# A change to a kernel

A Trainium2 kernel in Tile. Each change is traced through the code before it is run; then its result is given, and at the end why.

## The inputs

From the reference program:

~~~python
kernel_name = 'mk_adj_resnorm_d4_adj_64_5ca39a'
~~~

The reference program's inputs, by name, type and shape:

~~~text
x: float32 [8, 2048, 64]
adj: float32 [2048, 2048]
L0_gnn_embedding: float32 [2048, 16]
L0_gnn_weight: float32 [16, 3, 64, 64]
L0_gnn_bias: float32 [16, 64]
L1_gnn_H: float32 [2048, 64]
L1_gnn_W: float32 [64, 64]
L1_gnn_W_ind: float32 [64, 64]
L1_gnn_a_node: float32 [64]
L1_gnn_a_gn: float32 [64]
L1_gnn_a_ge: float32 [64]
L1_gnn_fcW: float32 [64, 128]
L1_gnn_fcb: float32 [128]
L1_gnn_av: float32 [128]
L2_gnn_weight_self: float32 [64, 64]
L2_gnn_weight_neighbor: float32 [64, 64]
L2_gnn_bias: float32 [64]
L3_gnn_W: float32 [64, 64]
~~~

## The kernel

This version passes the check below. Parts that the changes do not touch are left out, as marked.

~~~python
from contextlib import ExitStack, contextmanager
from functools import partial
import concourse.bass as bass
from concourse import mybir
import concourse.tile as tile
from concourse.masks import make_identity
from concourse._compat import with_exitstack
F32 = mybir.dt.float32
F32R = mybir.dt.float32r
AF = mybir.ActivationFunctionType
ALU = mybir.AluOpType
AX = mybir.AxisListType
PSUM = bass.MemoryType.PSUM
DRAM = bass.MemoryType.DRAM
B, N, C, E, D, K, J = 8, 2048, 64, 64, 16, 3, 128
P = 128
NT = N // P
NQ, QW = 4, 512
NP = B // 2
BC = B * C
# ... lines 21 to 26 left out
    def __init__(self, tiles, per=1):
        self.tiles, self.per = tiles, per
# ... lines 29 to 68 left out
):
# ... lines 70 to 83 left out
    cols_of = {
# ... lines 85 to 97 left out
    def layernorm(ln, r, dst, name, swap=False, mhalf=None):
# ... lines 99 to 104 left out
        sq = ln([P, BC], "sq", f"sq_{name}")
        nc.scalar.activation(sq, r, AF.Square, scale=C ** -0.5)
        var = ln([P, B], "var", f"var_{name}")
        nc.vector.tensor_reduce(var, b_view(sq), AX.X, ALU.add)
        rstd = ln([P, B], "rstd", f"rstd_{name}")
# ... lines 110 to 164 left out
    def program_order():
        traced = nc.cur_bb.bb.instructions
        before = traced[-1]
        yield
        start = next(k for k in reversed(range(len(traced))) if traced[k] is before) + 1
        last = ordered
# ... lines 171 to 198 left out
    def lists_flag(box, tot, pm, w, an, avc):
# ... lines 200 to 202 left out
        part = box[:, NT:2 * NT + E + 3]
# ... lines 204 to 216 left out
        sq = part[0:C, NT + E + 2:NT + E + 3]
# ... lines 218 to 223 left out
        nc.tensor.matmul(tot, ones, part, start=True, stop=True)
# ... lines 225 to 369 left out
    def first_product(own, pre, rawp, mskp, y_hi, y_lo, prepare, after, bias_in, midway, own_masks):
        x_hi, x_lo = buffer(own, 0, "x_hi"), buffer(own, 1, "x_lo")
        with tc.tile_pool(name="acc0", bufs=7, space=PSUM) as ps_acc, tc.tile_pool(
            name="sm0", bufs=1, space=PSUM
        ) as ps_s:
# ... lines 375 to 390 left out
            def node_bias(step):
                et, emb_sb, bn_all, rest = bias_in
                if step == 0:
                    tr = ps_acc.tile([P, 2, P], F32, tag="acc", name="tr_et")
# ... lines 395 to 404 left out
                    bp = ps_acc.tile([P, NT // 2, C], F32, tag="acc", name=f"bp_{half}")
# ... lines 406 to 451 left out
            with program_order():
                warm = [ps_acc.tile([P, P], F32, tag="acc", name=f"warm_{k}") for k in range(2)]
# ... lines 454 to 458 left out
                for n, (q, i, kk, h) in enumerate(pieces):
                    begin(n + 2)
                    if i + h == 0:
                        accs[q] = [
                            ps_acc.tile([P, BC], F32, tag="acc", name=f"y1p_{4 * q + jj}")
# ... lines 464 to 472 left out
                    for t in range(2):
                        mt = 4 * kk + 2 * h + t
# ... lines 475 to 486 left out
                    if (i, h) == (3, 1):
                        for jj in range(4):
                            j = 4 * q + jj
                            s = cols_of["s1"][:, j:j + 1]
                            nc.scalar.activation(r_(y_hi[:, j, :]), accs[q][jj], AF.Copy, scale=s)
                            nc.vector.scalar_tensor_tensor(
                                r_(y_lo[:, j, :]), accs[q][jj], s, y_hi[:, j, :],
                                op0=ALU.mult, op1=ALU.subtract,
                            )
                for _ in steps:
                    pass
                nc.vector.tensor_scalar(cols_of["s2"], cols_of["s1"], 2.0, None, op0=ALU.mult)
                tr = ps_acc.tile([P, NP, P], F32, tag="acc", name="try1_0")
                for pr in range(NP):
                    for part in (y_hi, y_lo):
                        nc.tensor.matmul(
                            tr[:, pr, :], r_(part[:, 0, pr * P:(pr + 1) * P]), r_(ident_r),
                            start=part is y_hi, stop=part is y_lo,
                        )
                y1T = own.tile([P, NP, P], F32, tag="b0_6", name="y1T_0")
                nc.scalar.copy(y1T, tr)
                acc = ps_acc.tile([P, BC], F32, tag="acc", name="y2p_0")
                for mt in range(NT):
                    for part in (y_hi, y_lo):
                        nc.tensor.matmul(
                            acc, r_(own_masks[mt // 8][:, mt % 8, :]), r_(part[:, mt, :]),
                            start=mt == 0 and part is y_hi, stop=mt == NT - 1 and part is y_lo,
                        )
                y2 = own.tile([P, BC], F32, tag="b0_10", name="y2_0")
                nc.scalar.activation(y2, acc, AF.Copy, scale=cols_of["s2"][:, 0:1])
        return {"y1": y1T, "y2n": y2}
    @with_exitstack
    def layer1(
        stack, own, wts, fcw_sb, fcb_sb, av_sb, fcg_sb, vecs, rden, hgr, aggp, agg_st, h_sb,
        i_hi, i_lo, mask_tile, times_mask, w2_sb, bias2_sb, ps_acc, early,
    ):
        l1 = stack.enter_context(tc.tile_pool(name="fl1", bufs=1))
        S = l1.tile([P, NT, P], F32, tag="S", name="S")
        NE = 4
        agg1, nagg = (
            l1.tile([P, BC], F32, tag=f"agg{i}", name=f"agg_{i}") for i in range(2)
        )
        minus1 = l1.tile([P, 1], F32, tag="minus1", name="minus1")
        nc.gpsimd.memset(minus1, -1.0)
        mhalf = l1.tile([P, B], F32, tag="mhalf", name="mhalf")
        nc.gpsimd.memset(mhalf, -0.5)
# ... lines 533 to 538 stand in the diff
                cols = slice(q * QW, (q + 1) * QW)
                nc.sync.dma_start(pT[:, cols], lists["pT"][q])
                nc.sync.dma_start(S[:, 4 * q:4 * q + 4, :], lists["S"][q])
            stage1 = ExitStack()
            ps_tr, ps_mm = (
                stage1.enter_context(tc.tile_pool(name=n, bufs=k, space=PSUM))
                for n, k in (("ftr", 1), ("fmm", 1))
            )
            with program_order():
# ... lines 548 to 551 left out
                low = slice(64, P)
                def parts(dst, full):
                    nc.vector.tensor_copy(r_(dst), full)
                    nc.vector.tensor_tensor(r_(dst[low]), full[low], dst[low], ALU.subtract)
# ... lines 556 to 569 stand in the diff
                    nc.tensor.matmul(fc[:, h, :], fcw_sb[rs], heT[rs], start=True, stop=True)
                th = fa.tile([P, 2, QW], F32, tag="the", name="the", bufs=1)
                nc.scalar.activation(th, fc, AF.Tanh, bias=fcg_sb)
                nc.vector.scalar_tensor_tensor(
                    b_view(he), b_view(agg), -1.0,
                    vecs[:, 2, :].unsqueeze(1).to_broadcast([P, B, C]), op0=ALU.add, op1=ALU.mult,
                )
                nc.vector.tensor_reduce(sums[:, 0, :], b_view(he), AX.X, ALU.add)
# ... lines 578 to 590 stand in the diff
                ese2 = fa.tile([P, 2, B], F32, tag="ese2", name="ese2", bufs=1)
                nc.vector.tensor_copy(r_(ese2[:, 0, :]), ese)
                nc.vector.tensor_tensor(r_(ese2[:, 1, :]), ese, ese2[:, 0, :], ALU.subtract)
# ... lines 594 to 600 left out
                def reciprocals(rec, low, lo, hi):
                    nc.vector.tensor_tensor(rec, rec, low, ALU.add)
                    nc.vector.tensor_scalar(rec, rec, TINY, None, op0=ALU.max)
                    nc.vector.reciprocal(hgr[:, lo:hi, 1, :], rec)
                dn = ps_tr.tile([P, NT, 2, B], F32, tag="tr", name="dnp")
                weight_sums(dn, 0, NE)
                nc.vector.tensor_copy(sums[:, 1, :], ese)
                parts(ext, sums)
                rec = fa.tile([P, NE, B], F32, tag="rec", name="rec", bufs=1)
                nc.scalar.copy(rec, dn[:, 0:NE, 0, :])
                reciprocals(rec, dn[:, 0:NE, 1, :], 0, NE)
                dn2 = ps_mm.tile([P, NT - NE, 2, B], F32, tag="mm", name="dnp2")
                weight_sums(dn2, NE, NT)
                nc.scalar.copy(late[0], dn2)
            stage1.close()
# ... lines 616 to 628 stand in the diff
            own.tile([P, BC], F32, tag=f"b1_{t}", name=f"x2_{t}") for t in range(NT)
        ])
        ps_g = stack.enter_context(tc.tile_pool(name="fg", bufs=1, space=PSUM))
        ps_m = stack.enter_context(tc.tile_pool(name="fm", bufs=2, space=PSUM))
        ps_s = stack.enter_context(tc.tile_pool(name="fs", bufs=1, space=PSUM))
        ps_fc = stack.enter_context(tc.tile_pool(name="ff", bufs=1, space=PSUM))
        extv = ext.rearrange("p k b -> p (k b)")
        def units(j, dst):
            ahead = j < 2
            t, gps, ds, ezs = {}, [None, None], [None, None], [None, None]
            def sx():
                oh = l1.tile([P, 4, P], F32, tag="oh", name=f"oh_{j}", bufs=4)
# ... lines 641 to 653 left out
            def copy_ST():
                t["ST"] = small("ST", f"ST_{j}", (P, P), 3)
                nc.scalar.copy(t["ST"], t["sm"][:, 0:P])
            def gates():
# ... lines 658 to 668 left out
            def tau():
                gate = t["gate"]
                nc.scalar.activation(gate, gate, AF.Tanh, scale=0.5)
                sig = small("sig", f"sig_{j}", (P, 4, B))
                nc.scalar.activation(sig, gate, AF.Copy, bias=0.5, scale=0.5)
                rest = small("rest", f"rest_{j}", (P, 4, B))
# ... lines 675 to 704 left out
            def lessen(i):
                n = 2 - i
                v = by_b(gps[i][:, 0:n])
                nc.vector.tensor_tensor(v, v, per_b(t["rest"], 2 * i, n), ALU.mult)
# ... lines 709 to 712 left out
            def dp():
                t["dp"] = ps_m.tile([P, BC], F32, tag="m", name=f"dp_{j}")
                nc.tensor.matmul(t["dp"], S[:, j, :], h_sb[:, j, :], start=True, stop=False)
                nc.tensor.matmul(t["dp"], r_(t["oh"][:, 3, :]), r_(nagg), start=False, stop=True)
            def t3():
                for b in range(B):
                    bc = slice(b * C, (b + 1) * C)
                    nc.scalar.activation(
                        ds[1][:, 1, bc], t["dp"][:, bc], AF.Copy, scale=t["sig"][:, 3, b:b + 1]
# ... lines 722 to 731 left out
            def add0():
                t["g"] = row("g", f"g_{j}")
# ... lines 734 to 737 left out
            def red():
                t["mv"] = ps_m.tile([P, BC], F32, tag="m", name=f"red_{j}")
                nc.tensor.matmul(t["mv"], t["ST"], ezs[1][:, 1], start=True, stop=True)
# ... lines 741 to 743 left out
            steps = dict(
                sx=sx, ST=copy_ST, gates=gates, tau=tau, dp=dp, t3=t3, a0=add0, ga=add1, red=red, g=g
            )
            for i in range(2):
                for name, f in (
                    ("ch", gated), ("gp", gather), ("m", lessen), ("z", mix), ("exp", exp),
                    ("e", elu), ("w", weight),
# ... lines 751 to 780 stand in the diff
            nc.gpsimd.tensor_tensor(r, g, xr, ALU.add)
            yield "xg"
            th = wts.tile([P, 2, BC], F32, tag="pm", name=f"th_{j}")
            fcs = []
            for i, src in enumerate((g, ind)):
# ... lines 786 to 793 left out
                if i == 1:
                    nc.scalar.activation(th, fcs[0], AF.Tanh, bias=fcg_sb)
                    yield "th0"
                fc = ps_fc.tile([P, 2, BC], F32, tag="fc", name=f"fc_{j}_{i}")
                for h in range(2):
                    rs = slice(h * 64, (h + 1) * 64)
                    nc.tensor.matmul(fc[:, h, :], fcw_sb[rs], sT[rs], start=True, stop=True)
                fcs.append(fc)
                yield f"fc{i}"
            nc.scalar.activation(fc, fc, AF.Tanh, bias=fcb_sb)
            yield "th1"
            nc.vector.tensor_tensor(th, fc, th, ALU.subtract)
            yield "sub"
            df = ps_s.tile([P, QW], F32, tag="sm", name=f"df_{j}")
            for half in range(2):
                for h in range(2):
                    k = 2 * half + h
                    nc.tensor.matmul(
                        df[32 * k:32 * k + 32, 0:2 * P], av32,
# ... lines 813 to 815 left out
            yield "df"
            rows = small("rows", f"rows_{j}", (P, 2 * P), 1)
            nc.scalar.activation(rows, df[:, 0:2 * P], AF.Tanh, scale=0.5)
            yield "rw"
            for l in range(2):
                transpose(df[:, (2 + l) * P:(3 + l) * P], rows[:, l * P:(l + 1) * P])
            yield "rt"
            sw = small("sw", f"sw_{j}")
            nc.scalar.copy(
                sw.rearrange("p (f l h) -> p l f h", l=2, h=2),
                df[:, 2 * P:4 * P]
                .rearrange("p (l f h e) -> p l f h e", l=2, f=2, h=2)[:, :, :, :, 0],
            )
            yield "sw"
            nc.vector.scalar_tensor_tensor(
                b_view(dlt), bcast(sw), 1.0, b_view(dlt), op0=ALU.add, op1=ALU.mult
            )
            yield "mult"
            nc.vector.scalar_tensor_tensor(r, dlt, 0.5, r, op0=ALU.mult, op1=ALU.add)
# ... lines 835 to 841 left out
            yield "centre"
            sq = row("sq", f"sq_{j}")
            nc.scalar.activation(sq, r, AF.Square, scale=C ** -0.5)
            yield "sq"
            var = small("var", f"var_{j}")
            nc.vector.tensor_reduce(var, b_view(sq), AX.X, ALU.add)
            yield "var"
            nc.gpsimd.tensor_scalar(var, var, EPS, None, op0=ALU.add)
            rstd = small("rstd", f"rstd_{j}")
            nc.gpsimd.tensor_tensor(rstd, var, mhalf, ALU.pow)
            yield "rstd"
            for b in range(B):
                bc = slice(b * C, (b + 1) * C)
                nc.scalar.activation(x2[:, j, bc], r[:, bc], AF.Copy, scale=rstd[:, b:b + 1])
            yield "x2"
        xT_of = {}
        def features2(j):
            tr = ps_m.tile([P, BC], F32, tag="m", name=f"tr2_{j}")
            for pr in range(NP):
                pc = slice(pr * P, (pr + 1) * P)
                transpose(tr[:, pc], x2[:, j, pc])
            xT_of[j] = small("sT", f"xT2_{j}", (P, BC))
# ... lines 864 to 870 stand in the diff
                for h in range(2):
                    rs = slice(h * 64, (h + 1) * 64)
                    nc.tensor.matmul(
# ... lines 874 to 877 left out
                return t[:, j, :].rearrange("p (r h c) -> p h r c", h=2, c=C)
            nc.scalar.copy(r_(by_half(i_hi)), mm[:, :, :, 0:C])
            nc.vector.tensor_tensor(by_half(x2), mm[:, :, :, C:2 * C], by_half(x2), ALU.add)
# ... lines 881 to 902 stand in the diff
                if 0 <= j < NT:
                    if who is unit:
                        who[j].pop(what)()
                        continue
# ... lines 907 to 949 stand in the diff
            m = own.tile([P, 4, P], F32, tag=f"b0_{home}", name=f"mp_{name}_{q}")
            nc.sync.dma_start(m, masks[j][:, 4 * q:4 * q + 4, :])
            parts.append(m)
        return Parts(parts)
    def layer0(
        own, l0s, rawp, mskp, ps_acc, ps_tr, ps_p, w_sb, emb_sb, bn_all, bad, deg, y_hi, y_lo,
        layer1s, load_weights, score_weights, late_weights, begun, l0, opening,
    ):
        h_sb, wb, vecs, av_sb, pm, es, hgr, aggp, rden, early = layer1s
        (raws, msk), terms, resid, norm, srow = begun, {}, {}, {}, {}
        x1s, xTs, hss, mds, scs, isplit, mms, tr15, dens = {}, {}, {}, {}, {}, {}, {}, [], {}
        homes = {"xT": (0, 1, 2), "xs": (3,), "ihi": (4,), "hs": (5,), "hsf": (15,), "y1T": (6, 7), "r": (8, 9),
                 "y2": (10,), "y2T": (11, 12), "cs": (13, 14)}
        turn = {"y1T": 0, "y2": 0}
        def tile(tag, name, shape=(P, BC), bufs=2):
            if tag in ("srow", "mhalf"):
                return l0.tile(list(shape), F32, tag=tag, name=name, bufs=bufs)
            if tag not in homes:
                return l0s.tile(list(shape), F32, tag=tag, name=name, bufs=bufs)
            turn[tag] = turn.get(tag, -1) + 1
            home = homes[tag][turn[tag] % len(homes[tag])]
            return own.tile(list(shape), F32, tag=f"b0_{home}", name=name)
        def load_adj(j):
            raws[j] = raws.get(j) or [load_half(rawp, j, h) for h in range(2)]
            srow[j] = tile("srow", f"srow_{j}", (P, P))
            nc.sync.dma_start(srow[j], s_row[0, j * P:(j + 1) * P].partition_broadcast(P))
        def load_x(j):
            xT = tile("xT", f"xT_{j}", (P, NP, P))
            nc.sync.dma_start(xT, xt[:, :, j * P:(j + 1) * P])
            terms[j] = {"x": xT, **({} if j else opening)}
# ... lines 980 to 1059 left out
        def product(j):
            acc = ps_acc.tile([P, BC], F32, tag="acc", name=f"y2p_{j}")
# ... lines 1062 to 1080 left out
        def counted(j, i):
            dp = ps_tr.tile([P, QW], F32, tag="tr", name=f"dgp_{j}")
# ... lines 1083 to 1114 left out
        def centred(j, step):
# ... lines 1116 to 1119 left out
            else:
# ... lines 1121 to 1123 left out
                sq = tile("y2", f"sq_l0_{j}")
                nc.scalar.activation(sq, r, AF.Square, scale=C ** -0.5)
                norm[j] = sq
        def normed(j, step):
            r = resid[j]
            if step == 1:
                var = tile("var", f"var_l0_{j}", (P, B), 1)
# ... lines 1131 to 1134 left out
            else:
                rstd = tile("rstd", f"rstd_l0_{j}", (P, B), 1)
# ... lines 1137 to 1150 left out
        def half_normed(bq, step):
# ... lines 1152 to 1155 left out
                    tile("rstd", f"rstd_l0_{j}", (P, B), 1), tile("y2", f"sq_l0_{j}")
                ]
                x1s[j] = tile("x1", f"x1_{j}", bufs=1)
            s, var, rstd, sq = norm[j]
# ... lines 1160 to 1176 left out
        def half_features(bq):
            j = NT - 1
            if bq == 0:
                xTs[j] = tile("xT1", f"xT1_{j}", (P, NP, P), 1)
                tr15.append(ps_p.tile([P, 2, 2, 4 * C], F32, tag="pp", name="trx_last"))
# ... lines 1182 to 1216 left out
        def copied(j, n, what):
            if what == "sc" and j not in scs:
                scs[j] = tile("sg", f"sg_{j}", (P, B, 2), 1)
            for h in range(2):
# ... lines 1221 to 1230 left out
                elif what == "hi":
                    nc.scalar.activation(
                        r_(half_of(parts_of(j)[0], n, h)), mm[:, :, C:2 * C], AF.Copy
                    )
                else:
                    hi, lo = (half_of(t, n, h) for t in parts_of(j))
                    nc.vector.tensor_tensor(r_(lo), mm[:, :, C:2 * C], hi, ALU.subtract)
        def project(j, n):
            projected(j, n)
            for what in ("hi", "h", "sc", "lo"):
                copied(j, n, what)
# ... lines 1242 to 1247 left out
        def half_weighted(n):
            j = NT - 1
            if n == 0:
                hss[j] = tile("hsf", f"hs_{j}")
            for h in range(2):
                weights = es[:, j].rearrange("p (r h) -> p h r", h=2)[:, h, 2 * n:2 * n + 2]
                nc.vector.scalar_tensor_tensor(
                    half_of(hss[j], n, h), mms[j, n][h][:, :, 0:C], 1.0,
                    weights.unsqueeze(2).to_broadcast([P, 2, C]), op0=ALU.add, op1=ALU.mult,
                )
        def half_gather(n):
            cols = slice(n * BC // 2, (n + 1) * BC // 2)
            nc.tensor.matmul(
                aggp[:, cols], mds[NT - 1], hss[NT - 1][:, cols], start=False, stop=n == 1
            )
        def weighted(j):
# ... lines 1264 to 1274 left out
            lo = tile("y1" if j == NT - 2 else "x1", f"hs_lo_{j}", bufs=1)
            nc.scalar.copy(r_(hi), hs)
            nc.gpsimd.tensor_tensor(r_(lo), hs, hi, ALU.subtract)
# ... lines 1278 to 1283 stand in the diff
        def spread():
            md = tile("md", f"md_{NT - 1}", (P, 2, E))
            nc.gpsimd.tensor_copy(md, pm[:, NT - 1, :].unsqueeze(1).to_broadcast([P, 2, E]))
            mds[NT - 1] = md.rearrange("p h e -> p (h e)")
        def industry_early():
            a = mask_parts(own, 0, (4, 6, 13, 14), "l1")
            acc = ps_acc.tile([P, BC], F32, tag="acc", name="ind_0")
            def steps():
                for mt in range(NT):
                    for part in (y_hi, y_lo):
                        nc.tensor.matmul(
                            acc, r_(a[:, mt, :]), r_(part[:, mt, :]),
                            start=mt == 0 and part is y_hi, stop=mt == NT - 1 and part is y_lo,
# ... lines 1297 to 1299 left out
            def go_on(n):
                for _ in range(n):
                    next(going, None)
# ... lines 1303 to 1318 left out
        def visit(j):
# ... lines 1320 to 1326 left out
            if j + 1 < NT:
                for _ in product(j + 1):
                    pass
# ... lines 1330 to 1334 left out
            if j == NT - 2:
                for t in range(len(kept_i)):
                    for y, kept_part in zip((y_hi, y_lo), kept_i[t]):
# ... lines 1338 to 1341 left out
            elif j > 2:
                nc.vector.tensor_tensor(rden, rden, dens[j - 2], ALU.add)
        def last_tile():
            last = NT - 1
            early[0](6)
            half_features(0)
            gather(last - 1)
            denp = ps_p.tile([P, 2, 2, 4 * C], F32, tag="pp", name="denp")[:, 0, 0, 0:B]
            nc.tensor.matmul(denp, mds[last - 1], es[:, last - 1, :], start=True, stop=False)
            projected(last, 0)
            half_normed(1, 0)
            half_normed(1, 1)
            copied(last, 0, "sc")
            weights_of(last, slice(0, 4))
            copied(last, 0, "h")
            copied(last, 0, "hi")
            half_normed(1, 2)
            half_weighted(0)
# ... lines 1360 to 1365 stand in the diff
            half_weighted(1)
            early[0](1)
            half_gather(0)
            nc.tensor.matmul(denp, mds[last], es[:, last, :], start=False, stop=True)
# ... lines 1370 to 1373 left out
            for what in ("h", "hi", "lo"):
                copied(last, 1, what)
        with program_order():
# ... lines 1377 to 1387 left out
            for j in range(NT):
                when(j + 2, load_adj)
                when(j + 2, load_x)
                for g in range(8):
                    weigh(j, g)
                    if g == 0:
                        if j == 0:
                            load_weights()
                        elif j == 2:
# ... lines 1397 to 1400 left out
                    elif g == 1:
# ... lines 1402 to 1406 left out
                    elif g == 2 and j == NT - 1:
                        normed(j - 1, 1)
                    elif g == 2 and j == 0:
# ... lines 1410 to 1445 left out
    def short_program(top):
# ... lines 1447 to 1485 left out
        big = top.enter_context(tc.tile_pool(name="big", bufs=1))
        y_hi = buffer(big, 0, "y_hi")
        y_lo = Tiles([
# ... lines 1489 to 1498 left out
        def mask_tile(pool, j, name):
            a = pool.tile([P, NT, P], F32, tag="mj", name=f"mj_{name}_{j}")
            nc.sync.dma_start(a, masks[j])
            return a
        def times_mask(acc, a, hi, lo, mt):
            for part in (hi, lo):
                nc.tensor.matmul(
                    acc, r_(a[:, mt, :]), r_(part[:, mt, :]),
                    start=mt == 0 and part is hi, stop=mt == NT - 1 and part is lo,
                )
        def ln_tiles(pool):
            return lambda shape, tag, name: pool.tile(shape, F32, tag=tag, name=name)
        own = top.enter_context(tc.tile_pool(name="own", bufs=1))
        agg_st, acc_st = ExitStack(), ExitStack()
        early = []
        with tc.tile_pool(name="l0", bufs=1) as l0, tc.tile_pool(
            name="raw", bufs=4
        ) as rawp, tc.tile_pool(name="msk", bufs=4) as mskp:
# ... lines 1517 to 1522 left out
            def ahead(h):
                begun[0][0].append(load_half(rawp, 0, h))
                own_masks.append(mask_half(mskp, begun[0][0][h], 0, h))
                begun[1][0, h] = own_masks[h]
            with tc.tile_pool(name="pre", bufs=1) as pre:
                opening = first_product(
                    own, pre, rawp, mskp, y_hi, y_lo, lambda ps: prepare(ps, pre), ahead, bias_in,
                    fetch, own_masks,
                )
            h_sb = buffer(own, 1, "h")
            ps_acc = acc_st.enter_context(tc.tile_pool(name="fi", bufs=1, space=PSUM))
            aggp = agg_st.enter_context(tc.tile_pool(name="fag", bufs=1, space=PSUM)).tile(
                [P, BC], F32, tag="agg", name="aggp"
            )
            with tc.tile_pool(name="l0s", bufs=2) as l0s, tc.tile_pool(
                name="trs0", bufs=2, space=PSUM) as ps_tr, tc.tile_pool(
                name="pps0", bufs=2, space=PSUM
            ) as ps_p:
                layer0(
                    own, l0s, rawp, mskp, ps_acc, ps_tr, ps_p, w_sb, emb_sb, bn_all, bad, deg,
                    y_hi, y_lo, (h_sb, wb, vecs, av_sb, pm, es, hgr, aggp, rden, early),
                    load_weights, score_weights, late_weights, begun, l0, opening,
                )
                s1, dinv = cols_of["s1"], cols_of["dinv"]
# ... lines 1547 to 1550 left out
                nc.vector.tensor_tensor(cols_of["dinv2"], dinv, dinv, ALU.mult)
                nc.vector.tensor_tensor(cols_of["sdinv"], s1, dinv, ALU.mult)
                nc.vector.tensor_scalar(deg, deg, 1.0, None, op0=ALU.max)
                nc.vector.reciprocal(deg, deg)
                nc.vector.tensor_tensor(cols_of["sdeg"], s1, deg, ALU.mult)
                nc.vector.tensor_reduce(bad[:, 0:1], bad, AX.X, ALU.add)
                sp = ps_tr.tile([P, QW], F32, tag="tr", name="badp")
                nc.tensor.matmul(sp[:, 0:1], ones, bad[:, 0:1], start=True, stop=True)
# ... lines 1559 to 1569 stand in the diff
            name="acc2", bufs=2, space=PSUM
        ) as ps_acc, tc.tile_pool(name="tr2", bufs=2, space=PSUM) as ps_tr, tc.tile_pool(
            name="mm2", bufs=2, space=PSUM
        ) as ps_mm:
# ... lines 1574 to 1581 left out
            v_hi = buffer(own, 0, "v_hi")
            v_lo01 = wts.tile([P, 2, BC], F32, tag="pm", name="v_lo01")
            v_lo = Tiles([v_lo01[:, t] for t in range(2)] + [
                ylop.tile([P, BC], F32, tag=f"b0_{t}", name=f"v_lo_{t}") for t in range(2, NT)
            ])
            def projected(j):
                xT = x_transposed(x2, j, f"l3_{j}")
# ... lines 1589 to 1593 left out
                di = cols_of["dinv"][:, j:j + 1]
                nc.scalar.activation(r_(v_hi[:, j, :]), mm, AF.Copy, scale=di)
                nc.vector.scalar_tensor_tensor(
                    r_(v_lo[:, j, :]), mm, di, v_hi[:, j, :], op0=ALU.mult, op1=ALU.subtract
                )
                nc.vector.scalar_tensor_tensor(
                    x2[:, j, :], mm, cols_of["dinv2"][:, j:j + 1], x2[:, j, :],
# ... lines 1601 to 1610 stand in the diff
                )
                layernorm(ln, r, x2[:, j, :], f"l2_{j}")
                if j:
                    projected(j - 1)
            projected(NT - 1)
            for j in range(NT):
                a = mask_tile(mjp, j, "l3")
                acc = ps_acc.tile([P, BC], F32, tag="acc", name=f"a3_{j}")
                for mt in range(NT):
                    times_mask(acc, a, v_hi, v_lo, mt)
                r = l2p.tile([P, BC], F32, tag="r", name=f"r3_{j}")
                nc.vector.scalar_tensor_tensor(
                    r, acc, cols_of["sdinv"][:, j:j + 1], x2[:, j, :], op0=ALU.mult, op1=ALU.add
                )
# ... lines 1625 to 1630 stand in the diff
        def ln(shape, tag, name):
            return lnp.tile(shape, F32, tag=tag, name=name)
        l02 = ExitStack()
# ... lines 1634 to 1643 left out
        def a_loader(pool):
            held = {}
            def piece(q, kk):
                if (q, kk) not in held:
                    if len(held) == AT_BUFS:
                        del held[next(iter(held))]
                    t = pool.tile([P, 4, QW], F32, tag="at", name=f"at_{q}_{kk}")
# ... lines 1651 to 1654 left out
        def a_times(piece, q, jj, rhs, acc):
            for mt in range(NT):
                nc.tensor.matmul(
                    acc,
                    piece(q, mt // 4)[:, mt % 4, jj * P:(jj + 1) * P],
                    rhs[:, mt, :],
                    start=mt == 0,
                    stop=mt == NT - 1,
                )
        with tc.tile_pool(name="gl0", bufs=1) as l0, tc.tile_pool(
            name="gat0", bufs=AT_BUFS
        ) as at0, tc.tile_pool(name="gacc0", bufs=2, space=PSUM) as ps_acc, tc.tile_pool(
            name="gtr0", bufs=2, space=PSUM
        ) as ps_tr, tc.tile_pool(name="gpp0", bufs=2, space=PSUM) as ps_p:
            piece = a_loader(at0)
            w_sb, emb_sb, fetch = load_w0(l0)
            for i in range(2 * K + 1):
# ... lines 1672 to 1685 left out
                    acc = ps_acc.tile([P, BC], F32, tag="acc", name=f"y1p_{j}")
# ... lines 1687 to 1707 left out
                    acc = ps_acc.tile([P, QW], F32, tag="acc", name=f"y2p_{q}_{pr}")
# ... lines 1709 to 1754 left out
        w1_sb = wts.tile([P, 2, P], F32, tag="w1", name="w1_sb")
# ... lines 1756 to 1791 left out
        with tc.tile_pool(name="g_h", bufs=1) as hp:
# ... lines 1793 to 1799 left out
            with tc.tile_pool(name="g_l1b", bufs=1) as l1b, tc.tile_pool(
                name="g_l1s", bufs=2
            ) as l1s, tc.tile_pool(name="g_trb", bufs=2, space=PSUM) as ps_tr, tc.tile_pool(
                name="g_mmb", bufs=4, space=PSUM
            ) as ps_mm, tc.tile_pool(name="g_aggb", bufs=1, space=PSUM) as ps_agg:
# ... lines 1805 to 1899 left out
            with tc.tile_pool(name="g_l1c", bufs=2) as l1c, tc.tile_pool(
                name="g_l1t", bufs=2
            ) as l1t, tc.tile_pool(name="g_l1z", bufs=2) as l1z, tc.tile_pool(
                name="g_trc", bufs=2, space=PSUM
            ) as ps_tr, tc.tile_pool(name="g_hb", bufs=2, space=PSUM) as ps_hb, tc.tile_pool(
                name="g_gp", bufs=1, space=PSUM
            ) as ps_g:
                def coefficients(pr):
                    l2 = l1c.tile([P, NT, 2, E], F32, tag="l2", name=f"l2_{pr}", bufs=1)
# ... lines 1909 to 1977 left out
                for i, (pr, half, f) in enumerate(steps):
                    if f == 0:
                        gp = ps_g.tile([P, HW], F32, tag="g", name=f"g_{pr}_{half}")
                    now, ready = ready, None
# ... lines 1982 to 1996 left out
        with tc.tile_pool(name="g_l1e", bufs=2) as l1e, tc.tile_pool(
            name="g_acce", bufs=2, space=PSUM
        ) as ps_acc, tc.tile_pool(name="g_fce", bufs=2, space=PSUM) as ps_fc, tc.tile_pool(
            name="g_dfe", bufs=2, space=PSUM
        ) as ps_df, tc.tile_pool(name="g_tre", bufs=2, space=PSUM) as ps_tr:
            for q in range(NQ):
                cols = slice(q * QW, (q + 1) * QW)
                dg = ps_df.tile([P, QW], F32, tag="df", name=f"dg_{q}")
# ... lines 2005 to 2009 left out
                for pr in range(NP):
                    acc = ps_acc.tile([P, QW], F32, tag="acc", name=f"ind_{q}_{pr}")
# ... lines 2012 to 2019 left out
                    ind = l1e.tile([P, QW], F32, tag="ind", name=f"indT_{q}_{pr}")
                    nc.vector.tensor_tensor(ind, acc, rdeg, ALU.mult)
                    g = gT[:, pr, cols]
                    df = ps_df.tile([P, QW], F32, tag="df", name=f"df_{q}_{pr}")
                    for n, (h, s) in enumerate((h, s) for h in range(2) for s in range(2)):
                        rs = slice(h * 64, (h + 1) * 64)
                        fc = ps_fc.tile([P, QW], F32, tag="fc", name=f"fc_{q}_{pr}_{n}")
# ... lines 2027 to 2035 left out
                for jj in range(4):
# ... lines 2037 to 2040 left out
                    xr = l1e.tile([P, BC], F32, tag="th", name=f"xr_{j}")
# ... lines 2042 to 2054 left out
        with tc.tile_pool(name="g_l2", bufs=1) as l2p, tc.tile_pool(
            name="g_acc2", bufs=2, space=PSUM
        ) as ps_acc, tc.tile_pool(name="g_tr2", bufs=2, space=PSUM) as ps_tr, tc.tile_pool(
# ... lines 2058 to 2088 left out
                    acc = ps_acc.tile([P, BC], F32, tag="acc", name=f"a2_{j}")
# ... lines 2090 to 2109 left out
                    acc = ps_acc.tile([P, BC], F32, tag="acc", name=f"a3_{j}")
# ... lines 2111 to 2120 left out
    needed = nc.values_load(
        flag[0:1, 0:1], min_val=0, max_val=1,
        skip_runtime_bounds_check_because="written as 0 or 1 above",
    )
# ... lines 2125 to 2127 left out
def kernel(**inputs):
# ... lines 2129 to 2159 left out
    for name, a in laid.items():
        arrays[f"in_{name}"] = np.ascontiguousarray(a)
        args.append(
            nc.dram_tensor(f"in_{name}", a.shape, mybir.dt.from_np(a.dtype), kind="ExternalInput").ap()
        )
    args.append(nc.dram_tensor("out_0", (N, BC), F32, kind="ExternalOutput").ap())
# ... lines 2166 to 2169 left out
~~~

## The check

Each version is built for the chip and then run in the instruction-level simulator with its race detector on. The run must end, and the outputs must be finite and agree with the reference within bounds. A version can fail by a data race, a semaphore race, a deadlock, NaN or inf, wrong values, a read of memory that it has not written, or a refusal by the build. The simulator fills memory that was never written with NaN and refuses most reads of bytes that still belong to an earlier tile. Tile gives a tile its slot at its first write; tiles of one tag take their slots in the order in which the code first writes them, while other ready work may be reordered; a deadlock over slots is found when the kernel is built.

## Change 1, to the kernel above

~~~diff
--- before.py
+++ after.py
@@ -533,6 +533,33 @@
         ext = l1.tile([P, 2, B], F32, tag="ext", name="ext")
         av32 = l1.tile([P, 32], F32, tag="av32", name="av32")
         nc.gpsimd.tensor_copy(av32, av_sb.to_broadcast([P, 32]))
+        turn = {}
+        homes = {"g": (0, 1, 2, 3), "dlt": (4, 5, 7), "ind": (14, 15), "r": (8, 9, 10),
+                 "xr": (6, 12), "sq": (13,)}
+        def row(tag, name):
+            turn[tag] = turn.get(tag, -1) + 1
+            home = homes[tag][turn[tag] % len(homes[tag])]
+            return own.tile([P, BC], F32, tag=f"b0_{home}", name=name)
+        def industry(j):
+            if j == 0:
+                acc = early[1]
+            else:
+                a = second if j == 1 else mask_tile(mjp, j, "l1")
+                acc = ps_acc.tile([P, BC], F32, tag="acc", name=f"ind_{j}")
+                for mt in range(NT):
+                    times_mask(acc, a, i_hi, i_lo, mt)
+                    if mt % 2 == 1 or j == 1:
+                        yield "i"
+            ind = row("ind", f"ind_{j}")
+            nc.scalar.activation(ind, acc, AF.Copy, scale=cols_of["sdeg"][:, j:j + 1])
+            ind_of[j] = ind
+            yield "ind"
+        g_of, ind_of, dlt_of = {}, {}, {}
+        product = {j: industry(j) for j in range(NT)}
+        second = mask_parts(own, 1, (7, 8, 9, 12), "l1b")
+        def ahead(n):
+            for _ in range(n):
+                assert next(product[1]) == "i"
         with tc.tile_pool(name="fa", bufs=2) as fa:
             pT = fa.tile([E, N], F32, tag="pT", name="pT", bufs=1)
             for q in range(NQ):
@@ -556,14 +583,15 @@
                 nc.vector.scalar_tensor_tensor(he, he, 1.0, agg, op0=ALU.min, op1=ALU.max)
                 sums = fa.tile([P, 2, B], F32, tag="sums", name="sums", bufs=1)
                 late = [own.tile([P, NT - NE, 2, B], F32, tag="b0_11", name="rest_sums")]
-                early[0](3)
+                early[0](NT)
+                assert next(product[0]) == "ind"
                 tr = ps_tr.tile([P, NP, P], F32, tag="tr", name="trhe")
                 for pr in range(NP):
                     transpose(tr[:, pr, :], he[:, pr * P:(pr + 1) * P])
                 heT = fa.tile([P, NP * P], F32, tag="hs", name="heT", bufs=3)
                 nc.scalar.copy(heT, tr.rearrange("p r c -> p (r c)"))
                 parts(agg1, agg)
-                early[0](1)
+                ahead(1)
                 fc = ps_mm.tile([P, 2, QW], F32, tag="mm", name="fche")
                 for h in range(2):
                     rs = slice(h * 64, (h + 1) * 64)
@@ -578,13 +606,14 @@
                 full = fa.tile([P, BC], F32, tag="full", name="full", bufs=1)
                 nc.vector.tensor_scalar(full, agg, -1.0, None, op0=ALU.mult)
                 parts(nagg, full)
-                early[0](1)
+                ahead(3)
                 sp = ps_tr.tile([P, QW], F32, tag="sm", name="sep")
                 for b in range(B):
                     nc.tensor.matmul(
                         sp[:, b:b + 1], th[:, b % 2, (b // 2) * P:(b // 2 + 1) * P], av_sb,
                         start=True, stop=True,
                     )
+                ahead(2)
                 ese = fa.tile([P, B], F32, tag="ese", name="ese", bufs=1)
                 nc.vector.tensor_scalar(ese, sp[:, 0:B], TOP, None, op0=ALU.min)
                 nc.scalar.activation(ese, ese, AF.Exp)
@@ -616,13 +645,6 @@
             agg_st.close()
         fw = stack.enter_context(tc.tile_pool(name="fw", bufs=2))
         mjp = stack.enter_context(tc.tile_pool(name="mj1", bufs=2))
-        turn = {}
-        homes = {"g": (0, 1, 2, 3), "dlt": (4, 5, 7), "ind": (14,), "r": (8, 9, 10),
-                 "xr": (6, 12), "sq": (13,)}
-        def row(tag, name):
-            turn[tag] = turn.get(tag, -1) + 1
-            home = homes[tag][turn[tag] % len(homes[tag])]
-            return own.tile([P, BC], F32, tag=f"b0_{home}", name=name)
         def small(tag, name, shape=(P, B), bufs=2):
             return fw.tile(list(shape), F32, tag=tag, name=name, bufs=bufs)
         x2 = Tiles([
@@ -751,30 +773,11 @@
                 ):
                     steps[f"{name}{i}"] = partial(f, i)
             return steps
-        def industry(j):
-            if j:
-                a = mask_tile(mjp, j, "l1")
-                acc = ps_acc.tile([P, BC], F32, tag="acc", name=f"ind_{j}")
-            else:
-                acc = early[1]
-            for mt in range(NT):
-                if j:
-                    times_mask(acc, a, i_hi, i_lo, mt)
-                if mt % 2 == 1:
-                    yield "i"
-            sdeg = cols_of["sdeg"][:, j:j + 1]
-            ind = row("ind", f"ind_{j}")
-            nc.scalar.activation(ind, acc, AF.Copy, scale=sdeg)
-            ind_of[j] = ind
-            yield "ind"
+        def mix_and_norm(j):
+            ind, g = ind_of[j], g_of[j]
             dlt = row("dlt", f"dlt_{j}")
-            nc.vector.scalar_tensor_tensor(
-                dlt, acc, sdeg, g_of[j], op0=ALU.mult, op1=ALU.subtract
-            )
-            dlt_of[j] = dlt
+            nc.vector.tensor_tensor(dlt, ind, g, ALU.subtract)
             yield "dlt"
-        def mix_and_norm(j):
-            ind, g, dlt = ind_of[j], g_of[j], dlt_of[j]
             xr = row("xr", f"xr_{j}")
             nc.sync.dma_start(xr, kept[j])
             r = row("r", f"r1_{j}")
@@ -864,7 +867,7 @@
             nc.scalar.copy(xT_of[j], tr)
         def layer2(j):
             xT = xT_of.pop(j)
-            pool, tag = ((ps_g, "g"), (ps_fc, "fc"))[j % 2]
+            pool, tag = place[-1]
             mm = pool.tile([P, 2, BC], F32, tag=tag, name=f"u_{j}")
             mm = mm.rearrange("p h (r c) -> p h r c", r=NP)
             for pr in range(NP):
@@ -881,22 +884,28 @@
             nc.vector.tensor_tensor(
                 r_(by_half(i_lo)), mm[:, :, :, 0:C], by_half(i_hi), ALU.subtract
             )
-        g_of, ind_of, dlt_of = {}, {}, {}
         unit = {j: units(j, g_of) for j in range(NT)}
         mixer = {j: mix_and_norm(j) for j in range(NT)}
-        product = {j: industry(j) for j in range(NT)}
         ramp = (
-            "0.sx 0.ST 0.gates 0.tau 0.ch0 0.gp0 0.gp1 0.dp 0.ind 0.ch1 0.m0 0.t3 1.sx 1.ST 0.m1 1.gates "
-            "1.tau 1.ch0 0.z0 0.exp0 0.z1 0.exp1 0.e0 0.w0 1.gp0 1.dp 0.e1 1.gp1 1.ch1 0.w1 "
-            "1.m0 1.z0 1.t3 1.exp0 0.a0 0.ga 1.m1 1.z1 1.exp1 0.red 2.sx 2.ST 1.e0 1.w0 2.gates 2.tau "
-            "2.ch0 0.g 1.e1 1.w1 1.a0"
+            "0.sx 0.ST 0.gates 0.tau rest 0.ch0 0.gp0 0.gp1 0.dp 0.m0 0.ch1 0.t3 1.sx 1.ST 1.gates 1.tau "
+            "1.ch0 1.i 1.i 1.i 1.i 0.z0 0.exp0 0.m1 0.z1 0.exp1 0.e0 0.w0 1.gp0 1.dp 1.i 0.e1 0.w1 "
+            "1.gp1 1.ch1 1.m0 1.z0 1.exp0 1.t3 0.a0 0.ga 1.i 0.red 1.m1 1.e0 1.w0 1.z1 1.exp1 1.i 2.sx "
+            "2.ST 2.gates 2.tau 2.ch0 1.i 1.i 1.i 0.g 1.e1 1.w1 1.a0"
         )
         turns = (
-            "q.ind u.gp0 o.rt o.sw u.m0 u.z0 q.dlt m.xg m.tr0 v.sx m.sT0 v.ST u.exp0 u.ch1 m.fc0 m.tr1 u.dp "
+            "q.ind u.gp0 o.rt o.sw u.m0 u.z0 m.dlt m.xg m.tr0 v.sx m.sT0 v.ST u.exp0 u.ch1 m.fc0 m.tr1 u.dp "
             "o.mult m.sT1 p.i m.th0 f.rstd u.t3 u.e0 p.i o.r m.fc1 v.gates u.w0 u.a0 o.s u.gp1 p.i "
             "v.tau p.i m.th1 u.m1 u.z1 s.ga p.i v.ch0 u.exp1 m.sub u.e1 o.centre s.red u.w1 f.x2 p.i "
             "m.df s.g o.sq m.rw o.var p.i p.i"
         )
+        ending = {
+            NT - 1: "q.ind o.rt o.sw m.dlt m.xg m.tr0 m.sT0 L m.fc0 m.tr1 o.mult m.sT1 s.ga s.red m.th0 m.fc1 "
+            "f.rstd o.r L m.th1 s.g o.s o.centre m.sub f.x2 o.sq L m.df K m.rw o.var L",
+            NT: "o.rt o.sw m.dlt m.xg m.tr0 m.sT0 L m.fc0 m.tr1 o.mult m.sT1 m.th0 m.fc1 f.rstd o.r L "
+            "m.th1 o.s o.centre m.sub f.x2 o.sq L m.df K m.rw o.var L",
+            NT + 1: "o.rt o.sw o.mult f.rstd o.r K o.s L o.centre f.x2 o.sq A A A o.var K A A A L",
+            NT + 2: "f.rstd f.x2 A A A A K L A A",
+        }
         done = set()
         def run(who, j, whats):
             for what in whats.split():
@@ -907,43 +916,54 @@
                     got = next(who[j])
                     assert got == what, (j, got, what)
                     done.add((what, j))
+        place = []
         def layer2_steps():
             features2(0)
             for j in range(NT):
-                while j + 1 < NT and ("x2", j + 1) not in done:
-                    yield
+                assert j + 1 == NT or ("x2", j + 1) in done
                 if j + 1 < NT:
                     features2(j + 1)
                 layer2(j)
                 yield
         last = layer2_steps()
+        def opening():
+            acc = ps_acc.tile([P, BC], F32, tag="acc", name="a2_0")
+            for mt in range(NT):
+                times_mask(acc, a_first, i_hi, i_lo, mt)
+                yield acc
         with program_order():
             for turn_ in ramp.split():
+                if turn_ == "rest":
+                    reciprocals(late[0][:, :, 0, :], late[0][:, :, 1, :], NE, NT)
+                    continue
                 j, what = turn_.split(".")
-                if what == "ind":
-                    early[0](NT)
-                    continue
-                run(unit, int(j), what)
-            run(product, 0, "i " * (NT // 2))
-            reciprocals(late[0][:, :, 0, :], late[0][:, :, 1, :], NE, NT)
+                run(product if what == "i" else unit, int(j), what)
             for t in range(1, NT + 3):
-                now = {"p": (product, t), "q": (product, t - 1), "u": (unit, t + 1), "v": (unit, t + 2),
+                now = {"p": (product, t + 1), "q": (product, t), "u": (unit, t + 1), "v": (unit, t + 2),
                        "s": (unit, t), "m": (mixer, t - 1), "o": (mixer, t - 2),
                        "f": (mixer, t - 3)}
-                for turn_ in turns.split():
-                    who, what = turn_.split(".")
-                    run(*now[who], what)
-                    if t > NT and 0 <= now[who][1] < NT:
-                        next(last, None)
-            a_first = mask_parts(own, 0, (11, 15, 0, 1), "l2")
+                if t == NT:
+                    a_first = mask_parts(own, 0, (11, 0, 1, 2), "l2")
+                    first = opening()
+                for turn_ in ending.get(t, turns).split():
+                    if turn_ in "KL":
+                        place.append((ps_fc, "fc") if turn_ == "K" else (ps_g, "g"))
+                        next(last)
+                    elif turn_ == "A":
+                        acc = next(first)
+                    else:
+                        who, what = turn_.split(".")
+                        run(*now[who], what)
             for _ in last:
+                pass
+            for acc in first:
                 pass
             for j in range(NT):
                 nc.gpsimd.tensor_tensor(
                     b_view(x2[:, j, :]), b_view(x2[:, j, :]),
                     bias2_sb.unsqueeze(1).to_broadcast([P, B, C]), ALU.add,
                 )
-        return x2, a_first
+        return x2, acc
     def mask_parts(own, j, homes, name):
         parts = []
         for q, home in enumerate(homes):
@@ -1278,6 +1298,8 @@
             hss[j] = hi, lo
         def gather(j):
             for part in hss[j]:
+                if j == NT - 2 and part is hss[j][1]:
+                    early[0](2)
                 nc.tensor.matmul(
                     aggp, r_(mds[j]), r_(part), start=j == 0 and part is hss[0][0], stop=False
                 )
@@ -1360,6 +1382,7 @@
             copied(last, 0, "lo")
             early[0](3)
             half_features(1)
+            early[0](1)
             projected(last, 1)
             copied(last, 1, "sc")
             weights_of(last, slice(4, 8))
@@ -1559,11 +1582,10 @@
                 nc.vector.tensor_scalar(bad[:, 0:1], sp[:, 0:1], 0.5, None, op0=ALU.is_lt)
                 nc.vector.tensor_tensor(bad[:, 0:1], bad[:, 0:1], fine, ALU.mult)
                 nc.vector.tensor_scalar(flag, bad[:, 0:1], -1.0, 1.0, op0=ALU.mult, op1=ALU.add)
-        x2, a_first = layer1(
+        x2, a2_first = layer1(
             own, wts, fcw_sb, fcb_sb, av_sb, fcg_sb, vecs, rden, hgr, aggp, agg_st, h_sb, y_hi,
             y_lo, mask_tile, times_mask, w2_sb, bias2_sb, ps_acc, early,
         )
-        acc_st.close()
         with tc.tile_pool(name="mj2", bufs=3) as mjp, tc.tile_pool(
             name="l2", bufs=2
         ) as l2p, tc.tile_pool(name="ylo", bufs=1) as ylop, tc.tile_pool(
@@ -1601,10 +1623,12 @@
                     op0=ALU.mult, op1=ALU.add,
                 )
             for j in range(NT):
-                a = mask_tile(mjp, j, "l2") if j else a_first
-                acc = ps_acc.tile([P, BC], F32, tag="acc", name=f"a2_{j}")
-                for mt in range(NT):
-                    times_mask(acc, a, y_hi, y_lo, mt)
+                acc = a2_first
+                if j:
+                    a = mask_tile(mjp, j, "l2")
+                    acc = ps_acc.tile([P, BC], F32, tag="acc", name=f"a2_{j}")
+                    for mt in range(NT):
+                        times_mask(acc, a, y_hi, y_lo, mt)
                 r = l2p.tile([P, BC], F32, tag="r", name=f"r2_{j}")
                 nc.vector.scalar_tensor_tensor(
                     r, acc, cols_of["s1"][:, j:j + 1], x2[:, j, :], op0=ALU.mult, op1=ALU.add
@@ -1625,6 +1649,7 @@
                 o = l2p.tile([P, BC], F32, tag="o", name=f"o_{j}")
                 layernorm(ln, r, o, f"l3_{j}")
                 nc.scalar.dma_start(out[j * P:(j + 1) * P, :], o)
+        acc_st.close()
     def general_program(ctx):
         gen = ctx.enter_context(tc.tile_pool(name="gen", bufs=1))
         lnp = ctx.enter_context(tc.tile_pool(name="ln", bufs=2))
~~~

### Trace

1. The hunks, in order.
 - `row`, `homes` and `industry` move ahead of stage `fa`. "ind" gains home 15, and `second` loads mask 1 into b0_7, 8, 9, 12.
 - In `fa`, `early[0](NT)` and `product[0]` run, then `ahead(1)`, `ahead(3)`, `ahead(2)`.
 - The old `row` and `industry` go, and `dlt` becomes `tensor_tensor(dlt, ind, g, subtract)` in the mixer.
 - `layer2` takes its PSUM slot from `place`.
 - `ramp`, `turns` and the new `ending` are rewritten. `opening` starts a2_0 in `ps_acc`, with mask 0 in b0_11, 0, 1, 2.
 - Layer 0 takes extra `early[0](2)` and `early[0](1)`.
 - The caller uses `a2_first`, and `acc_st.close()` moves to the end.

2. Names. Does a closure run before its names exist? `industry` bodies are generators. `second` is assigned before the first `ahead`, and `mjp` is assigned before product 2 is stepped at t=1. `place`, `a_first` and `first` are set before the first K/L and A. `early[1]` and `cols_of["sdeg"]` are written before `layer1` is called. All names are bound.

3. Early product. Do the extra steps read y_hi[15] too soon? Before `copied(last, 1, …)` the counts are 6+2+3+1 and, after `projected`, 1 more, which is 13. At one mt per step (the yield line is left out) that reaches mt 12, and the last tile is mt 15. `early[0](NT)` finishes the rest inside `fa`, after layer 0. The matmuls now placed inside `gather` go to `ind_0` in pool fi, while `aggp` is in pool fag. These are different banks, so neither group's start flag clears the other's bits; the Trainium skill's PSUM page makes the clear per bank and quadrant.

4. `ind_0` goes to b0_14, which holds the last early mask part. Its readers are mt 12..15, all issued by `early[0](NT)` before the activation, so Tile's release covers them. `ind_1`'s first matmul takes the single "acc" slot after that activation has read `early[1]`. The old second read, for `dlt`, is gone, and `ind_of` supplies it.

5. Mask 1 parts. Homes 7, 8, 9, 12 held layer-0 y1T, r and y2T tiles, finished before `layer1`. Later writers are r_0→8 and xr_0→6 at t=1, xr_1→12 and r_1→9 at t=2, and dlt_2→7 at t=3. Does product 1 end before those? It yields every mt, 16 times: 1+3+2=6 in `fa`. The ramp gives 4+1+1+1+3=10, total 16. Then `q.ind` at t=1 gets "ind", so the assert agrees and the parts are free.

6. Products 2 to 15 yield 8 "i". The `turns` string has 8 `p.i`. At t=1 it drives product 2, at t=14 product 15. At t=15 `q.ind` takes product 15, and later turns hold no p or q. The count closes.

7. Row lifetimes. ind_j is written at t=j and read by mixer j at t=j+1 (`m.dlt` to `m.tr1`). ind_{j+2} reuses that home at t=j+2, after those reads. dlt_j is used until `o.r` at t=j+2, and its three homes return at t=j+4. New operands: `ind` and `g` are both SBUF, 128 partitions, so the VectorE subtract is legal.

8. Mixer sequence: dlt xg tr0 sT0 fc0 tr1 sT1 th0 fc1 th1 sub df rw rt sw mult r s centre sq var rstd x2. For t=15 and 16 the m, o and f words follow it. t=17 has o for 15 and f for 14, and t=18 has f for 15. Unit words in the ramp are complete for 0, and for 1 except ga, red, g, which `s` does at t=1. Moving m0 before ch1 matches the order already in `turns`, and `ch1` still precedes `t3`.

9. Layer 2 steps. K/L counts are 5, 5, 4, 2, total 16. Step k asserts x2 of k+1. Steps 0–4 at t=15 need at most 5, while x2 is done to 11. Steps 10, 11, 12 at t=17 need 11, 12, 13, done by t=16. Step 13 needs 14, and `f.x2` precedes that L. Step 14 at t=18 follows x2 of 15. Every assert holds.

10. Overwriting `i_hi`. layer2(0) writes i_hi[0] while industry products read all mt. The last such read is product 15, issued at t=14, and layer 2 starts at t=15, so Tile orders the overwrite. In the other direction, `opening` needs the new values: at t=17 A reads mt 0–2 with layer 2 done through 11, then 3–5. At t=18 it reads 6–9, then 10, 11 after step 15, and the loop reads 12–15. No stale row is read.

11. a_first homes 0, 1, 2 last held g_12, g_13, g_14. g_14 is read by mixer 14 at t=15. g_15 is in home 3. The load is issued at t=16. b0_11 held `rest_sums`, consumed at "rest" in the ramp. These close.

12. Can slots of "sT" deadlock? At t=15 the first L comes between `m.sT0` and `m.fc0`. It runs `features2(0)`, `features2(1)`, `layer2(0)`. If the mixer's sT tile (creation line left out) shares that tag with two slots, sT_14_0, xT2_0 and xT2_1 overlap. The ACT copy of xT2_1 then waits for layer2(0)'s matmuls. On PE the order is the transposes into two "m" slots, layer2(0) reading xT2_0 into ps_g, then fc0 into ps_fc. None of these needs xT2_1, and ps_fc was freed by `sub` of mixer 13. So layer2(0)'s matmuls run, the slot frees and the copy proceeds. At t=16 layer2(5) frees xT2_5 likewise. This is a stall, with no cycle in the printed lines.

13. PSUM for K and L. "g" is last used by unit 15's gather at t=14, so L owns it. K comes after `sub`, when fc is free, and the next fc waits for layer 2's reads. `s.red` holds one "m" slot until `s.g` while tr2 uses the other.

14. Banks. layer1 needs 1+2+2+1+2=8, as before. In layers 2/3 the pools take 2+2+2=6, plus fi kept open, giving 7 of 8. `a2_first` was completed with stop at mt 15 and its slot is not reused, so its later vector read is valid.

15. Forecast: no certain fault appears. The riskiest new access is xT2_1's slot at the first L, closed by layer2(0)'s independence on PE. Next is layer 2 overwriting `i_hi`, closed by product 15's last `p.i` at t=14. The left-out ordering code and sT line carry the remaining doubt, as a build deadlock.

Verdict before the run: it passes the check (chance of passing: 80 in 100).

### Result

The version passed the check. It also gave the right result on a Trainium2 chip.

## Why change 1 passed

A near version deadlocked:

~~~text
DeadlockException: Deadlock detected!
Tile u_1_8889 (needed by I-8890, InstMatmult from kernel.py::876) is waiting for a slot of tag 'fc' of pool 'ff' (bufs=1); all of that tag's slots are held by fc_14_1_8875.
If the tiles on a line above must be live at the same time, raise bufs= for their tag or give some of them another tag.
  line 2189, in kernel: with tile.TileContext(nc) as tc:
~~~

From that version to this one:

~~~diff
--- before.py
+++ after.py
@@ -868,5 +868,5 @@
         def layer2(j):
             xT = xT_of.pop(j)
-            pool, tag = ((ps_g, "g"), (ps_fc, "fc"))[j % 2]
+            pool, tag = place[-1]
             mm = pool.tile([P, 2, BC], F32, tag=tag, name=f"u_{j}")
             mm = mm.rearrange("p h (r c) -> p h r c", r=NP)
@@ -901,9 +901,9 @@
         ending = {
             NT - 1: "q.ind o.rt o.sw m.dlt m.xg m.tr0 m.sT0 L m.fc0 m.tr1 o.mult m.sT1 s.ga s.red m.th0 m.fc1 "
-            "f.rstd o.r L m.th1 s.g o.s L o.centre m.sub f.x2 o.sq L m.df m.rw o.var L",
+            "f.rstd o.r L m.th1 s.g o.s o.centre m.sub f.x2 o.sq L m.df K m.rw o.var L",
             NT: "o.rt o.sw m.dlt m.xg m.tr0 m.sT0 L m.fc0 m.tr1 o.mult m.sT1 m.th0 m.fc1 f.rstd o.r L "
-            "m.th1 o.s L o.centre m.sub f.x2 o.sq L m.df m.rw o.var L",
-            NT + 1: "o.rt o.sw o.mult f.rstd o.r L o.s L o.centre f.x2 o.sq A A A o.var L A A A L",
-            NT + 2: "f.rstd f.x2 A A A A L L A A",
+            "m.th1 o.s o.centre m.sub f.x2 o.sq L m.df K m.rw o.var L",
+            NT + 1: "o.rt o.sw o.mult f.rstd o.r K o.s L o.centre f.x2 o.sq A A A o.var K A A A L",
+            NT + 2: "f.rstd f.x2 A A A A K L A A",
         }
         done = set()
@@ -917,4 +917,5 @@
                     assert got == what, (j, got, what)
                     done.add((what, j))
+        place = []
         def layer2_steps():
             features2(0)
@@ -946,5 +947,6 @@
                     first = opening()
                 for turn_ in ending.get(t, turns).split():
-                    if turn_ == "L":
+                    if turn_ in "KL":
+                        place.append((ps_fc, "fc") if turn_ == "K" else (ps_g, "g"))
                         next(last)
                     elif turn_ == "A":
~~~

The weakest place is the single slot of tag "fc" in `ps_fc`. Layer 2 now starts at t = NT - 1, while mixer 14 still uses that slot.

The near version chose the pool by `((ps_g, "g"), (ps_fc, "fc"))[j % 2]`. Its second `L` stood at "m.fc1 f.rstd o.r L m.th1". That `L` is layer2(1), so `u_1` wanted "fc" while `fc_14_1` held it. The readers of `fc_14_1`, the Tanh of `th1` and the subtraction of `sub`, are written later, and the block is under `program_order()`. The wait therefore has no end. The message names both tiles; that the kept order completes the cycle is likely, since most of `program_order` is left out.

Here `pool, tag = place[-1]` sends that `L` to `ps_g`, whose last gather tile belongs to unit 15 at t = 14. `K`, the only layer-2 word that takes "fc", follows `m.sub` and `m.df` wherever a mixer uses fc.

The kernel before the change also alternated by `j % 2`, but called `next(last, None)` only for `t > NT`. There `m` is mixer 16 or more and holds no fc tile.

The rule is from the message and the check's text: a one-slot tag must be released before its next tile's first write. The deadlock was found while building, so that version gave no program.

The trace in hindsight. The forecast was right. Step 13 decided it: "K comes after `sub`, when fc is free", with L kept in `ps_g`. The recounts hold: 6 + 10 = 16 yields of product 1, 8 `p.i` per turn, layer-2 steps 5 + 5 + 4 + 2 = 16, and 13 early products. Step 12 rested on a guessed tag for the mixer's transposed tile. Steps 3, 4 and 13 also lean on left-out lines: the early yield, its mask read, and the gather tiles' pool. The result settles the doubt of a build deadlock and the extra early products. It does not show which slot `xT2_1` takes.

To carry over. When a later stage is interleaved into an earlier one under a kept program order, check for each one-slot PSUM tag they share that the last reader of the live tile is written before the newcomer's first write. Do this word by word in the schedule.
